# A change to a kernel

A Trainium2 kernel in Tile for eight cores. Each change is traced through the code before it is run; then its result is given, and at the end why.

## The inputs

From the reference program:

~~~python
kernel_name = 'mk_flamingo_gated_d1_seqx_r4_1efb4c'
~~~

The reference program's inputs, by name, type and shape, before any split over the cores:

~~~text
x: bfloat16 [8, 256, 512]
ctx_512: bfloat16 [8, 256, 128]
g_xattn: bfloat16 [1]
g_ffn: bfloat16 [1]
L0_xattn_q_norm_w: bfloat16 [512]
L0_xattn_k_norm_w: bfloat16 [128]
L0_xattn_w_out: bfloat16 [512, 512]
L0_ffn_A: bfloat16 [64, 16, 512]
L0_ffn_B: bfloat16 [64, 512, 16]
L0_ffn_W: bfloat16 [512, 512]
L0_ffn_bias: bfloat16 [512]
~~~

## The kernel

This version passes the check below.

~~~python
import math
import numpy as np
import ml_dtypes
import concourse.bass as bass
import concourse.tile as tile
from concourse import mybir
from concourse.libnrt import PhysicalAddress, get_dma_mask_from_physical, logical_to_physical_core_id
BF = mybir.dt.bfloat16
F32 = mybir.dt.float32
ALU = mybir.AluOpType
ACTF = mybir.ActivationFunctionType
AX = mybir.AxisListType
T = 256
C = 512
NT = 2
HD = 32
NEG = -1e30
def input_shard_spec():
    ax = ("core_a", "core_b", "hbm")
    return {"x": (ax, None, None), "ctx_512": (ax, None, None)}
def _consts():
    inv = 1.0 / 10000.0 ** (np.arange(0, HD, 2, dtype=np.float32) / HD)
    fr = np.outer(np.arange(T, dtype=np.float32), inv)
    emb = np.concatenate([fr, fr], -1)
    cos, sin = np.cos(emb), np.sin(emb)
    sgn = np.concatenate([-np.ones(16), np.ones(16)])
    sin = sin * sgn[None]
    cos = cos.reshape(NT, 128, HD).transpose(1, 0, 2).reshape(128, NT * HD)
    sin = sin.reshape(NT, 128, HD).transpose(1, 0, 2).reshape(128, NT * HD)
    p = np.arange(128)
    ident = np.eye(128)
    mq = np.where(p[None, :] > p[:, None], NEG, 0.0)
    mk = mq.T.copy()
    bd = (p[:, None] // 64 == p[None, :] // 64) / 16.0
    ff = (p[:, None] % 64 == np.arange(64)[None, :]) * 1.0
    ones = np.ones((128, 32))
    parts = dict(cos=cos, sin=sin, ident=ident, mq=mq, mk=mk, bd=bd, ff=ff, ones=ones)
    off, o = {}, 0
    for k, v in parts.items():
        off[k] = (o, v.shape[1])
        o += v.shape[1]
    arr = np.concatenate(list(parts.values()), 1).astype(ml_dtypes.bfloat16)
    return arr, off
def kernel(tc, ins, outs):
    nc = tc.nc
    x, ctx = ins["x"], ins["ctx_512"]
    wo_d, A_d, B_d, W_d = (ins[k][:] for k in ("L0_xattn_w_out", "L0_ffn_A", "L0_ffn_B", "L0_ffn_W"))
    out = outs[0][:]
    carr, coff = _consts()
    cdram = nc.inline_tensor(carr)
    X = mybir.AxisListType.X
    import contextlib
    with contextlib.ExitStack() as st:
        sb = st.enter_context(tc.sbuf_pool(name="sb", bufs=1))
        wk = st.enter_context(tc.sbuf_pool(name="wk", bufs=2))
        pt_pool = st.enter_context(tc.sbuf_pool(name="ptp", bufs=6))
        big = st.enter_context(tc.psum_pool(name="big", bufs=3))
        one = st.enter_context(tc.psum_pool(name="one", bufs=2))
        x_sb = sb.tile([128, NT, C], BF, name="x_sb")
        cst = sb.tile([128, carr.shape[1]], BF, name="cst")
        ctx_sb = sb.tile([128, NT, 128], BF, name="ctx_sb")
        qw = sb.tile([128, C], BF, name="qw")
        kw = sb.tile([128, 128], BF, name="kw")
        g2 = sb.tile([128, 2], BF, name="g2")
        bias_b = sb.tile([128, C], BF, name="bias_b")
        w_sb = sb.tile([128, 4, C], BF, name="w_sb")
        wo_sb = sb.tile([128, 4, C], BF, name="wo_sb")
        A_sb = sb.tile([128, 8, C], BF, name="A_sb")
        B_sb = sb.tile([128, 8200], BF, name="B_sb")
        nc.sync.dma_start(out=x_sb[:], in_=x[0].rearrange("(t p) c -> p t c", p=128))
        nc.sync.dma_start(out=ctx_sb[:], in_=ctx[0].rearrange("(t p) c -> p t c", p=128))
        nc.sync.dma_start(out=cst[:], in_=cdram[:, :])
        nc.scalar.dma_start(out=qw[:], in_=ins["L0_xattn_q_norm_w"][:].partition_broadcast(128))
        nc.scalar.dma_start(out=kw[:], in_=ins["L0_xattn_k_norm_w"][:].partition_broadcast(128))
        wo_nat = sb.tile([128, 4, C], BF, name="wo_nat")
        nc.sync.dma_start(out=wo_nat[:], in_=wo_d.rearrange("(a p) e -> p a e", p=128))
        nc.sync.dma_start(out=g2[:, 0:1], in_=ins["g_xattn"][:].partition_broadcast(128))
        nc.sync.dma_start(out=g2[:, 1:2], in_=ins["g_ffn"][:].partition_broadcast(128))
        Av = A_d.rearrange("a (rh r8) h -> rh a r8 h", rh=2)
        nc.sync.dma_start(out=A_sb[0:64], in_=Av[0])
        nc.sync.dma_start(out=A_sb[64:128], in_=Av[1])
        nc.sync.dma_start(out=w_sb[:], in_=W_d.rearrange("(a p) e -> p a e", p=128))
        nc.sync.dma_start(out=bias_b[:], in_=ins["L0_ffn_bias"][:].partition_broadcast(128))
        Bv = B_d.rearrange("a j r -> a (j r)")
        nc.gpsimd.dma_start(out=B_sb[0:64, 8:8200], in_=Bv)
        nc.gpsimd.dma_start(out=B_sb[64:128, 0:8192], in_=Bv)
        def cc(name):
            o, n = coff[name]
            return cst[:, o : o + n]
        ident, bd, ff, ones = cc("ident"), cc("bd"), cc("ff"), cc("ones")
        cosv = cc("cos").rearrange("p (t d) -> p t d", t=NT)
        sinv = cc("sin").rearrange("p (t d) -> p t d", t=NT)
        bcst = sb.tile([128, 2], F32, name="bcst")
        nc.vector.memset(bcst[:, 0:1], 1e-10)
        nc.vector.memset(bcst[:, 1:2], 1e-5)
        ssq = sb.tile([128, NT], F32, name="ssq")
        junk = sb.tile([128, 128], BF, name="junk")
        for t in range(NT):
            nc.scalar.activation(junk[:], ctx_sb[:, t, :], ACTF.Square, accum_out=ssq[:, t : t + 1])
        rk = sb.tile([128, NT], F32, name="rk")
        nc.scalar.activation(rk[:], ssq[:], ACTF.Ln, scale=1.0 / 128, bias=bcst[:, 1:2])
        nc.scalar.activation(rk[:], rk[:], ACTF.Exp, scale=-0.5)
        tg = sb.tile([128, 2], F32, name="tg")
        nc.scalar.activation(tg[:], g2[:], ACTF.Exp, scale=2.0)
        nc.vector.tensor_scalar(tg[:], tg[:], 1.0, None, ALU.add)
        nc.vector.reciprocal(tg[:], tg[:])
        nc.vector.tensor_scalar(tg[:], tg[:], -2.0, 1.0, ALU.mult, ALU.add)
        def bc(ap, shape):
            return ap.to_broadcast(shape) if hasattr(ap, "to_broadcast") else ap.broadcast_to(shape)
        def tables(w, nh, name):
            cw = sb.tile([128, NT, nh * HD], BF, name="c" + name)
            sw = sb.tile([128, NT, nh * HD], BF, name="s" + name)
            w3 = w.rearrange("p (h d) -> p h d", d=HD)
            w4 = w.rearrange("p (h s d) -> p h s d", s=2, d=16)
            for t in range(NT):
                nc.gpsimd.tensor_tensor(
                    cw[:, t, :].rearrange("p (h d) -> p h d", d=HD),
                    w3,
                    cosv[:, t, :].unsqueeze(1).broadcast_to([128, nh, HD]),
                    ALU.mult,
                )
                so = sw[:, t, :].rearrange("p (h s d) -> p h s d", s=2, d=16)
                for s in range(2):
                    nc.gpsimd.tensor_tensor(
                        so[:, :, s, :],
                        w4[:, :, 1 - s, :],
                        sinv[:, t, s * 16 : s * 16 + 16].unsqueeze(1).broadcast_to([128, nh, 16]),
                        ALU.mult,
                    )
            return cw, sw
        ckw, skw = tables(kw[:], 4, "kw")
        cqw, sqw = tables(qw[:], 16, "qw")
        kn = sb.tile([128, NT, 128], BF, name="kn")
        for t in range(NT):
            nc.vector.tensor_scalar(kn[:, t, :], ctx_sb[:, t, :], rk[:, t : t + 1], None, ALU.mult)
        k1 = sb.tile([128, NT, 128], BF, name="k1")
        k2 = sb.tile([128, NT, 128], BF, name="k2")
        kr = sb.tile([128, NT, 128], BF, name="kr")
        nc.vector.tensor_tensor(k1[:], kn[:], ckw[:], ALU.mult)
        for s in range(2):
            v = lambda a: a[:].rearrange("p t (h s d) -> p (t h) s d", s=2, d=16)
            nc.vector.tensor_tensor(v(k2)[:, :, s, :], v(kn)[:, :, 1 - s, :], v(skw)[:, :, s, :], ALU.mult)
        nc.vector.tensor_tensor(kr[:], k1[:], k2[:], ALU.add)
        kT = sb.tile([128, NT * 128], BF, name="kT")
        psk = one.tile([128, 1024], BF, name="tp")
        for t in range(NT):
            nc.tensor.transpose(psk[:, t * 128 : t * 128 + 128], kr[:, t, :], ident)
        nc.scalar.copy(kT[:], psk[:, 0:256])
        qT = sb.tile([128, NT, 4, 128], BF, name="qT")
        for t in range(NT):
            st6 = wk.tile([128, 6], F32, name="st6")
            mv_ = wk.tile([128, 2], F32, name="mv_")
            r = wk.tile([128, 1], F32, name="r")
            nc.vector.bn_stats(st6[:], x_sb[:, t, :])
            nc.vector.bn_aggr(mv_[:], st6[:])
            nc.scalar.activation(r[:], mv_[:, 1:2], ACTF.Ln, scale=1.0 + 1e-5, bias=bcst[:, 0:1])
            nc.scalar.activation(r[:], r[:], ACTF.Exp, scale=-0.5)
            q = wk.tile([128, C], BF, name="q")
            q1 = wk.tile([128, C], BF, name="q1")
            q2 = wk.tile([128, C], BF, name="q2")
            qr = wk.tile([128, C], BF, name="qr")
            nc.vector.tensor_scalar(q[:], x_sb[:, t, :], mv_[:, 0:1], r[:], ALU.subtract, ALU.mult)
            nc.vector.tensor_tensor(q1[:], q[:], cqw[:, t, :], ALU.mult)
            v = lambda a: a.rearrange("p (h s d) -> p h s d", s=2, d=16)
            for s in range(2):
                nc.vector.tensor_tensor(v(q2[:])[:, :, s, :], v(q[:])[:, :, 1 - s, :], v(sqw[:, t, :])[:, :, s, :], ALU.mult)
            vin = lambda a: a[:].rearrange("p (c n d) -> p c n d", c=4, n=4)
            vout = qr[:].rearrange("p (n c d) -> p c n d", c=4, n=4)
            nc.vector.tensor_tensor(vout, vin(q1), vin(q2), ALU.add)
            psq = one.tile([128, 1024], BF, name="tp")
            for n in range(4):
                nc.tensor.transpose(psq[:, n * 128 : n * 128 + 128], qr[:, n * 128 : n * 128 + 128], ident)
            nc.scalar.copy(qT[:, t].rearrange("p n q -> p (n q)"), psq[:, 0:512])
        for a in range(4):
            nc.gpsimd.tensor_copy(
                wo_sb[:, a, :].rearrange("p (n c d) -> p c n d", n=4, c=4),
                wo_nat[:, a, :].rearrange("p (c n d) -> p c n d", c=4, n=4),
            )
        woT = sb.tile([128, 4, C], BF, name="woT")
        for n2 in range(2):
            ps = one.tile([128, 1024], BF, name="tp")
            for k in range(2):
                n = n2 * 2 + k
                for jc in range(4):
                    src = wo_sb[:, jc, n * 128 : n * 128 + 128]
                    nc.tensor.transpose(ps[:, k * 512 + jc * 128 : k * 512 + jc * 128 + 128], src, ident)
            nc.scalar.activation(woT[:, n2 * 2 : n2 * 2 + 2, :].rearrange("p a b -> p (a b)"), ps[:], ACTF.Copy, scale=tg[:, 0:1])
        AT = sb.tile([128, 4, 8, 128], BF, name="AT")
        for hc in range(4):
            ps = one.tile([128, 1024], BF, name="tp")
            for r8 in range(8):
                nc.tensor.transpose(ps[:, r8 * 128 : r8 * 128 + 128], A_sb[:, r8, hc * 128 : hc * 128 + 128], ident)
            nc.vector.tensor_copy(AT[:, hc].rearrange("p a b -> p (a b)"), ps[:])
        WT = sb.tile([128, 4, C], BF, name="WT")
        for h2 in range(2):
            ps = one.tile([128, 1024], BF, name="tp")
            for k in range(2):
                hc = h2 * 2 + k
                for jc in range(4):
                    nc.tensor.transpose(ps[:, k * 512 + jc * 128 : k * 512 + jc * 128 + 128], w_sb[:, jc, hc * 128 : hc * 128 + 128], ident)
            nc.scalar.copy(WT[:, h2 * 2 : h2 * 2 + 2, :].rearrange("p a b -> p (a b)"), ps[:])
        tgb = sb.tile([128, C], F32, name="tgb")
        nc.gpsimd.tensor_scalar(tgb[:], bias_b[:], tg[:, 1:2], None, ALU.mult)
        mq4 = cc("mq").unsqueeze(1)
        mk4 = cc("mk").unsqueeze(1).broadcast_to([128, 4, 128])
        scale = 1.0 / math.sqrt(HD)
        mine = sb.tile([128, NT, C], BF, name="mine")
        nm = sb.tile([128, NT, 16], BF, name="nm")
        for t in range(NT):
            nk = (t + 1) * 128
            hb = 8 if t == 0 else 4
            for i in range(16 // hb):
                psA = big.tile([128, hb, nk], F32, name="big")
                for b in range(2):
                    m = hb // 2
                    nc.tensor.matmul(
                        psA[:, b * m : b * m + m, t * 128 : t * 128 + 128],
                        ident,
                        mq4.broadcast_to([128, m, 128]),
                        start=True,
                        stop=False,
                        skip_group_check=True,
                    )
                for h in range(hb):
                    c, n = divmod(i * hb + h, 4)
                    nc.tensor.matmul(
                        psA[:, h, :],
                        qT[32 * c : 32 * c + 32, t, n, :],
                        kT[32 * c : 32 * c + 32, 0:nk],
                        start=False,
                        stop=True,
                        skip_group_check=True,
                    )
                nc.vector.tensor_reduce(nm[:, t, i * hb : i * hb + hb], psA[:], X, ALU.max, negate=True)
            units = [(c, kt) for c in range(4) for kt in range(t + 1)]
            pts = {}
            for u in range(0, len(units), 2):
                psS = big.tile([128, 2, 4, 128], F32, name="big")
                PT = pt_pool.tile([128, 2, 4, 128], BF, name="PT")
                for k in range(2):
                    c, kt = units[u + k]
                    nc.tensor.matmul(psS[:, k], kT[32 * c : 32 * c + 32, kt * 128 : kt * 128 + 128], qT[32 * c : 32 * c + 32, t, :, :], start=True, stop=False, skip_group_check=True)
                    if kt == t:
                        nc.tensor.matmul(psS[:, k], ident, mk4, start=False, stop=False, skip_group_check=True)
                    for n in range(4):
                        nc.tensor.matmul(psS[:, k, n, :], nm[:, t, c * 4 + n : c * 4 + n + 1].broadcast_to([128, 128]), ident, start=False, stop=True, skip_group_check=True)
                    pts[c, kt] = PT[:, k].rearrange("p n q -> p (n q)")
                nc.scalar.activation(PT[:].rearrange("p a n q -> p (a n q)"), psS[:].rearrange("p a n q -> p (a n q)"), ACTF.Exp, scale=scale)
            psO = big.tile([128, 2, 512], F32, name="big")
            for c in range(4):
                for kt in range(t + 1):
                    for w in range(2):
                        lhs = ctx_sb[:, kt, 32 * c : 32 * c + 32] if w == 0 else ones
                        nc.tensor.matmul(psO[32 * c : 32 * c + 32, w, :], lhs, pts[c, kt], start=kt == 0, stop=kt == t, skip_group_check=True, tile_position=(0, 32 * c))
            rs = wk.tile([128, 512], F32, name="rs")
            nc.scalar.activation(rs[:], psO[:, 1, :], ACTF.Ln)
            nc.scalar.activation(rs[:], rs[:], ACTF.Exp, scale=-1.0)
            OT = wk.tile([128, 4, 128], BF, name="OT")
            nc.vector.tensor_tensor(OT[:].rearrange("p n q -> p (n q)"), psO[:, 0, :], rs[:], ALU.mult)
            psX = one.tile([128, 512], F32, name="tp")
            for n in range(4):
                nc.tensor.matmul(psX[:], OT[:, n, :], woT[:, n, :], start=n == 0, stop=n == 3)
            x2 = wk.tile([128, C], F32, name="x2")
            s2 = wk.tile([128, 1], F32, name="s2")
            nc.vector.scalar_tensor_tensor(x2[:], psX[:], 1.0, x_sb[:, t, :], ALU.mult, ALU.add, accum_out=s2[:])
            xc = wk.tile([128, C], BF, name="xc")
            nc.vector.tensor_scalar(xc[:], x2[:], 512.0, s2[:], ALU.mult, ALU.subtract)
            x2b = wk.tile([128, C], F32, name="x2b")
            nc.gpsimd.tensor_tensor(x2b[:], x2[:], tgb[:], ALU.add)
            r2 = wk.tile([128, 1], F32, name="r2")
            junk2 = wk.tile([128, C], BF, name="junk2")
            nc.scalar.activation(junk2[:], xc[:], ACTF.Square, scale=1.0 / 512, accum_out=r2[:])
            nc.scalar.activation(r2[:], r2[:], ACTF.Ln, scale=1.0 / 512, bias=bcst[:, 1:2])
            nc.scalar.activation(r2[:], r2[:], ACTF.Exp, scale=-0.5)
            nc.vector.tensor_scalar(r2[:], r2[:], tg[:, 1:2], 1.0 / 512, ALU.mult, ALU.mult)
            psx = one.tile([128, 1024], BF, name="tp")
            for hc in range(4):
                nc.tensor.transpose(psx[:, hc * 128 : hc * 128 + 128], xc[:, hc * 128 : hc * 128 + 128], ident)
            xT = wk.tile([128, 4, 128], BF, name="xT")
            nc.vector.tensor_copy(xT[:].rearrange("p a b -> p (a b)"), psx[:, 0:512])
            psV = big.tile([128, 8, 128], F32, name="big")
            for r8 in range(8):
                for hc in range(4):
                    nc.tensor.matmul(psV[:, r8, :], AT[:, hc, r8, :], xT[:, hc, :], start=hc == 0, stop=hc == 3)
            sq = wk.tile([128, 8, 128], BF, name="sq")
            nc.scalar.activation(sq[:].rearrange("p a b -> p (a b)"), psV[:].rearrange("p a b -> p (a b)"), ACTF.Square, scale=1.0 / 512)
            psN = one.tile([128, 64], F32, name="tp")
            for r8 in range(8):
                nc.tensor.matmul(psN[:], sq[:, r8, :], ff, start=r8 == 0, stop=r8 == 7)
            top = wk.tile([128, 8], F32, name="top")
            nc.vector.max(top[:], psN[:])
            mask = wk.tile([128, 2, 64], BF, name="mask")
            nc.vector.tensor_scalar(mask[:], psN[:].unsqueeze(1).broadcast_to([128, 2, 64]), top[:, 3:4], None, ALU.is_ge)
            psM = one.tile([128, 128], F32, name="tp")
            nc.tensor.matmul(psM[:], mask[:].rearrange("p a b -> p (a b)"), ident)
            mE = wk.tile([128, 128], BF, name="mE")
            nc.vector.tensor_copy(mE[:], psM[:])
            mE8 = mE[:].unsqueeze(1).broadcast_to([128, 8, 128])
            mv = wk.tile([128, 8, 128], BF, name="mv")
            nc.vector.tensor_tensor(mv[:], psV[:], mE8, ALU.mult)
            psE = big.tile([128, 8, 128], F32, name="big")
            for k in range(2):
                nc.tensor.matmul(psE[:, k * 4 : k * 4 + 4, :], bd, mv[:, k * 4 : k * 4 + 4, :])
            u = wk.tile([128, 8, 128], BF, name="u")
            nc.vector.tensor_tensor(u[:], psE[:], mE8, ALU.mult)
            psF = one.tile([128, 512], F32, name="tp")
            for hc in range(4):
                nc.tensor.matmul(psF[:], xT[:, hc, :], WT[:, hc, :], start=hc == 0, stop=False)
            Bs = B_sb[:, 8:8200].rearrange("p (j r) -> p j r", r=16)
            for r8 in range(8):
                nc.tensor.matmul(psF[:], u[:, r8, :], Bs[:, :, r8], start=False, stop=r8 == 7)
            nc.vector.scalar_tensor_tensor(mine[:, t, :], psF[:], r2[:], x2b[:], ALU.mult, ALU.add)
        recv = sb.tile([128, 8, NT, C], BF, name="recv")
        outv = out.rearrange("r (t p) c -> p r t c", p=128)
        with tc.collective(replica_groups=[list(range(8))], shared_outs=[recv[:]], sems=1) as col:
            for arm in tc.SwitchCoreId([mybir.EngineType.Pool], n=128):
                rank = arm.logical % 8
                dst_phys = logical_to_physical_core_id(arm.logical - rank, arm.node_id_4, trn_type="TRN2")
                pa = PhysicalAddress.from_phys(dst_phys, node_id=arm.node_id_4)
                mask_ = get_dma_mask_from_physical(arm.pa.phys, dst_phys)
                if rank != 0:
                    eng = [e for e in range(16) if mask_ >> e & 1]
                    col.remote_dma(recv[:, rank], mine[:], remote_sem=col.sems[0], pid=pa.pnc, routing_id=pa.rid, dma_engine_mask=sum(1 << e for e in eng[:8]))
                else:
                    col.wait_entry_barrier(synchronizes=[recv[:]])
                    col.wait_inc(col.sems[0], 7 * 8, acquire=[recv[:]])
                    nc.gpsimd.dma_start(out=outv[:, 1:8], in_=recv[:, 1:8])
                    nc.gpsimd.dma_start(out=outv[:, 0], in_=mine[:])
~~~

## The check

Each version is built for the chip and then run in the instruction-level simulator with its race detector on. The run must end, and the outputs must be finite and agree with the reference within bounds. A version can fail by a data race, a semaphore race, a deadlock, NaN or inf, wrong values, a read of memory that it has not written, or a refusal by the build. The simulator fills memory that was never written with NaN and refuses most reads of bytes that still belong to an earlier tile. Tile gives a tile its slot at its first write; tiles of one tag take their slots in the order in which the code first writes them, while other ready work may be reordered; a deadlock over slots is found when the kernel is built.

## Change 1, to the kernel above

~~~diff
--- before.py
+++ after.py
@@ -1,3 +1,4 @@
+import contextlib
 import math
 import numpy as np
 import ml_dtypes
@@ -9,12 +10,12 @@
 F32 = mybir.dt.float32
 ALU = mybir.AluOpType
 ACTF = mybir.ActivationFunctionType
-AX = mybir.AxisListType
+ENG = mybir.EngineType
 T = 256
 C = 512
 NT = 2
 HD = 32
-NEG = -1e30
+EPS = 1e-5
 def input_shard_spec():
     ax = ("core_a", "core_b", "hbm")
     return {"x": (ax, None, None), "ctx_512": (ax, None, None)}
@@ -29,12 +30,9 @@
     sin = sin.reshape(NT, 128, HD).transpose(1, 0, 2).reshape(128, NT * HD)
     p = np.arange(128)
     ident = np.eye(128)
-    mq = np.where(p[None, :] > p[:, None], NEG, 0.0)
-    mk = mq.T.copy()
     bd = (p[:, None] // 64 == p[None, :] // 64) / 16.0
     ff = (p[:, None] % 64 == np.arange(64)[None, :]) * 1.0
-    ones = np.ones((128, 32))
-    parts = dict(cos=cos, sin=sin, ident=ident, mq=mq, mk=mk, bd=bd, ff=ff, ones=ones)
+    parts = dict(cos=cos, sin=sin, ident=ident, bd=bd, ff=ff)
     off, o = {}, 0
     for k, v in parts.items():
         off[k] = (o, v.shape[1])
@@ -48,14 +46,11 @@
     out = outs[0][:]
     carr, coff = _consts()
     cdram = nc.inline_tensor(carr)
-    X = mybir.AxisListType.X
-    import contextlib
     with contextlib.ExitStack() as st:
         sb = st.enter_context(tc.sbuf_pool(name="sb", bufs=1))
         wk = st.enter_context(tc.sbuf_pool(name="wk", bufs=2))
-        pt_pool = st.enter_context(tc.sbuf_pool(name="ptp", bufs=6))
-        big = st.enter_context(tc.psum_pool(name="big", bufs=3))
-        one = st.enter_context(tc.psum_pool(name="one", bufs=2))
+        big = st.enter_context(tc.psum_pool(name="big", bufs=2))
+        one = st.enter_context(tc.psum_pool(name="one", bufs=4))
         x_sb = sb.tile([128, NT, C], BF, name="x_sb")
         cst = sb.tile([128, carr.shape[1]], BF, name="cst")
         ctx_sb = sb.tile([128, NT, 128], BF, name="ctx_sb")
@@ -67,199 +62,191 @@
         wo_sb = sb.tile([128, 4, C], BF, name="wo_sb")
         A_sb = sb.tile([128, 8, C], BF, name="A_sb")
         B_sb = sb.tile([128, 8200], BF, name="B_sb")
-        nc.sync.dma_start(out=x_sb[:], in_=x[0].rearrange("(t p) c -> p t c", p=128))
+        mine = [sb.tile([128, C], BF, name=f"mine{t}") for t in range(NT)]
+        recv = [sb.tile([128, 8, C], BF, name=f"recv{t}") for t in range(NT)]
+        outv = out.rearrange("r (t p) c -> p r t c", p=128)
+        st.enter_context(tc.manual_schedule())
+        xv = x[0].rearrange("(t p) c -> p t c", p=128)
         nc.sync.dma_start(out=ctx_sb[:], in_=ctx[0].rearrange("(t p) c -> p t c", p=128))
-        nc.sync.dma_start(out=cst[:], in_=cdram[:, :])
-        nc.scalar.dma_start(out=qw[:], in_=ins["L0_xattn_q_norm_w"][:].partition_broadcast(128))
+        nc.scalar.dma_start(out=cst[:], in_=cdram[:, :])
+        nc.sync.dma_start(out=x_sb[:, 0], in_=xv[:, 0])
         nc.scalar.dma_start(out=kw[:], in_=ins["L0_xattn_k_norm_w"][:].partition_broadcast(128))
-        wo_nat = sb.tile([128, 4, C], BF, name="wo_nat")
-        nc.sync.dma_start(out=wo_nat[:], in_=wo_d.rearrange("(a p) e -> p a e", p=128))
-        nc.sync.dma_start(out=g2[:, 0:1], in_=ins["g_xattn"][:].partition_broadcast(128))
-        nc.sync.dma_start(out=g2[:, 1:2], in_=ins["g_ffn"][:].partition_broadcast(128))
+        nc.sync.dma_start(out=qw[:], in_=ins["L0_xattn_q_norm_w"][:].partition_broadcast(128))
+        nc.scalar.dma_start(out=g2[:, 0:1], in_=ins["g_xattn"][:].partition_broadcast(128))
+        nc.sync.dma_start(out=x_sb[:, 1], in_=xv[:, 1])
+        nc.sync.dma_start(out=wo_sb[:], in_=wo_d.rearrange("(a p) e -> p a e", p=128))
         Av = A_d.rearrange("a (rh r8) h -> rh a r8 h", rh=2)
         nc.sync.dma_start(out=A_sb[0:64], in_=Av[0])
         nc.sync.dma_start(out=A_sb[64:128], in_=Av[1])
+        nc.sync.dma_start(out=g2[:, 1:2], in_=ins["g_ffn"][:].partition_broadcast(128))
         nc.sync.dma_start(out=w_sb[:], in_=W_d.rearrange("(a p) e -> p a e", p=128))
         nc.sync.dma_start(out=bias_b[:], in_=ins["L0_ffn_bias"][:].partition_broadcast(128))
         Bv = B_d.rearrange("a j r -> a (j r)")
-        nc.gpsimd.dma_start(out=B_sb[0:64, 8:8200], in_=Bv)
-        nc.gpsimd.dma_start(out=B_sb[64:128, 0:8192], in_=Bv)
+        nc.sync.dma_start(out=B_sb[0:64, 8:8200], in_=Bv)
+        nc.sync.dma_start(out=B_sb[64:128, 0:8192], in_=Bv)
         def cc(name):
             o, n = coff[name]
             return cst[:, o : o + n]
-        ident, bd, ff, ones = cc("ident"), cc("bd"), cc("ff"), cc("ones")
+        ident, bd, ff = cc("ident"), cc("bd"), cc("ff")
         cosv = cc("cos").rearrange("p (t d) -> p t d", t=NT)
         sinv = cc("sin").rearrange("p (t d) -> p t d", t=NT)
-        bcst = sb.tile([128, 2], F32, name="bcst")
-        nc.vector.memset(bcst[:, 0:1], 1e-10)
-        nc.vector.memset(bcst[:, 1:2], 1e-5)
+        nc.scalar.preload_act_table_set("exp_and_others")
+        npw = sb.tile([128, 3], F32, name="npw")
+        nc.gpsimd.memset(npw[:, 0:2], -0.5)
+        nc.gpsimd.memset(npw[:, 2:3], -1.0)
+        def rsqrt(dst, src, a, b):
+            nc.gpsimd.tensor_scalar(dst, src, a, b, ALU.mult, ALU.add)
+            nc.gpsimd.tensor_tensor(dst, dst, npw[:, 0 : dst.shape[1]], ALU.pow)
+        krz = sb.tile([128, NT, 4, 128], BF, name="krz")
+        vau = sb.tile([128, NT, 4, 34], BF, name="vau")
+        nc.gpsimd.memset(krz[:], 0.0)
+        nc.gpsimd.memset(vau[:, :, :, 32:34], 1.0)
+        def flat(ap):
+            n = len(ap.shape)
+            return ap if n == 2 else ap.rearrange("p a b -> p (a b)") if n == 3 else ap.rearrange("p a b c -> p (a b c)")
         ssq = sb.tile([128, NT], F32, name="ssq")
         junk = sb.tile([128, 128], BF, name="junk")
+        rk = sb.tile([128, NT], F32, name="rk")
         for t in range(NT):
             nc.scalar.activation(junk[:], ctx_sb[:, t, :], ACTF.Square, accum_out=ssq[:, t : t + 1])
-        rk = sb.tile([128, NT], F32, name="rk")
-        nc.scalar.activation(rk[:], ssq[:], ACTF.Ln, scale=1.0 / 128, bias=bcst[:, 1:2])
-        nc.scalar.activation(rk[:], rk[:], ACTF.Exp, scale=-0.5)
-        tg = sb.tile([128, 2], F32, name="tg")
-        nc.scalar.activation(tg[:], g2[:], ACTF.Exp, scale=2.0)
-        nc.vector.tensor_scalar(tg[:], tg[:], 1.0, None, ALU.add)
-        nc.vector.reciprocal(tg[:], tg[:])
-        nc.vector.tensor_scalar(tg[:], tg[:], -2.0, 1.0, ALU.mult, ALU.add)
-        def bc(ap, shape):
-            return ap.to_broadcast(shape) if hasattr(ap, "to_broadcast") else ap.broadcast_to(shape)
-        def tables(w, nh, name):
-            cw = sb.tile([128, NT, nh * HD], BF, name="c" + name)
-            sw = sb.tile([128, NT, nh * HD], BF, name="s" + name)
-            w3 = w.rearrange("p (h d) -> p h d", d=HD)
-            w4 = w.rearrange("p (h s d) -> p h s d", s=2, d=16)
-            for t in range(NT):
-                nc.gpsimd.tensor_tensor(
-                    cw[:, t, :].rearrange("p (h d) -> p h d", d=HD),
-                    w3,
-                    cosv[:, t, :].unsqueeze(1).broadcast_to([128, nh, HD]),
-                    ALU.mult,
+        rsqrt(rk[:], ssq[:], 1.0 / 128, EPS)
+        SC = 1.0 / math.sqrt(HD)
+        def rot(dst, src, sn, nh):
+            v = lambda a: a.rearrange("p h (s d) -> p h s d", s=2)
+            for s in range(2):
+                nc.vector.tensor_tensor(
+                    v(dst)[:, :, s, :], v(src)[:, :, 1 - s, :], sn[:, s * 16 : s * 16 + 16].unsqueeze(1).broadcast_to([128, nh, 16]), ALU.mult
                 )
-                so = sw[:, t, :].rearrange("p (h s d) -> p h s d", s=2, d=16)
-                for s in range(2):
-                    nc.gpsimd.tensor_tensor(
-                        so[:, :, s, :],
-                        w4[:, :, 1 - s, :],
-                        sinv[:, t, s * 16 : s * 16 + 16].unsqueeze(1).broadcast_to([128, nh, 16]),
-                        ALU.mult,
-                    )
-            return cw, sw
-        ckw, skw = tables(kw[:], 4, "kw")
-        cqw, sqw = tables(qw[:], 16, "qw")
-        kn = sb.tile([128, NT, 128], BF, name="kn")
-        for t in range(NT):
-            nc.vector.tensor_scalar(kn[:, t, :], ctx_sb[:, t, :], rk[:, t : t + 1], None, ALU.mult)
-        k1 = sb.tile([128, NT, 128], BF, name="k1")
-        k2 = sb.tile([128, NT, 128], BF, name="k2")
-        kr = sb.tile([128, NT, 128], BF, name="kr")
-        nc.vector.tensor_tensor(k1[:], kn[:], ckw[:], ALU.mult)
-        for s in range(2):
-            v = lambda a: a[:].rearrange("p t (h s d) -> p (t h) s d", s=2, d=16)
-            nc.vector.tensor_tensor(v(k2)[:, :, s, :], v(kn)[:, :, 1 - s, :], v(skw)[:, :, s, :], ALU.mult)
-        nc.vector.tensor_tensor(kr[:], k1[:], k2[:], ALU.add)
-        kT = sb.tile([128, NT * 128], BF, name="kT")
-        psk = one.tile([128, 1024], BF, name="tp")
-        for t in range(NT):
-            nc.tensor.transpose(psk[:, t * 128 : t * 128 + 128], kr[:, t, :], ident)
-        nc.scalar.copy(kT[:], psk[:, 0:256])
+        kn = sb.tile([128, NT, 4, 32], BF, name="kn")
+        k1 = sb.tile([128, NT, 4, 32], BF, name="k1")
+        k2 = sb.tile([128, NT, 4, 32], BF, name="k2")
+        kTz = sb.tile([128, NT, 4, 128], BF, name="kTz")
+        def k_path():
+            for t in range(NT):
+                nc.vector.scalar_tensor_tensor(
+                    kn[:, t].rearrange("p a b -> p (a b)"), ctx_sb[:, t, :], rk[:, t : t + 1], kw[:], ALU.mult, ALU.mult
+                )
+            nc.vector.tensor_tensor(k1[:], kn[:], cosv.unsqueeze(2).broadcast_to([128, NT, 4, HD]), ALU.mult)
+            for t in range(NT):
+                rot(k2[:, t], kn[:, t], sinv[:, t], 4)
+            for t in range(NT):
+                kout = krz[:, t].rearrange("p a b -> p (a b)")
+                kout = bass_diag(kout)
+                nc.vector.tensor_tensor(kout, k1[:, t], k2[:, t], ALU.add)
+        def bass_diag(ap):
+            return ap_diag(ap)
+        def ap_diag(ap):
+            v = ap.rearrange("p (x d) -> p x d", d=32)
+            return v[:, 0:16:5, :]
+        def k_T():
+            ps = one.tile([128, 1024], BF, name="tp")
+            for t in range(NT):
+                for c in range(4):
+                    nc.tensor.transpose(ps[:, (t * 4 + c) * 128 : (t * 4 + c) * 128 + 128], krz[:, t, c, :], ident)
+            for t in range(NT):
+                nc.scalar.copy(kTz[:, t].rearrange("p a b -> p (a b)"), ps[:, t * 512 : t * 512 + 512])
         qT = sb.tile([128, NT, 4, 128], BF, name="qT")
-        for t in range(NT):
+        qr_ = {}
+        def q_path(t):
             st6 = wk.tile([128, 6], F32, name="st6")
             mv_ = wk.tile([128, 2], F32, name="mv_")
             r = wk.tile([128, 1], F32, name="r")
             nc.vector.bn_stats(st6[:], x_sb[:, t, :])
             nc.vector.bn_aggr(mv_[:], st6[:])
-            nc.scalar.activation(r[:], mv_[:, 1:2], ACTF.Ln, scale=1.0 + 1e-5, bias=bcst[:, 0:1])
-            nc.scalar.activation(r[:], r[:], ACTF.Exp, scale=-0.5)
-            q = wk.tile([128, C], BF, name="q")
-            q1 = wk.tile([128, C], BF, name="q1")
-            q2 = wk.tile([128, C], BF, name="q2")
+            rsqrt(r[:], mv_[:, 1:2], 1.0 + EPS, EPS * EPS)
+            q = wk.tile([128, 16, HD], BF, name="q")
+            qn = wk.tile([128, 16, HD], BF, name="qn")
+            q1 = wk.tile([128, 16, HD], BF, name="q1")
+            q2 = wk.tile([128, 16, HD], BF, name="q2")
             qr = wk.tile([128, C], BF, name="qr")
-            nc.vector.tensor_scalar(q[:], x_sb[:, t, :], mv_[:, 0:1], r[:], ALU.subtract, ALU.mult)
-            nc.vector.tensor_tensor(q1[:], q[:], cqw[:, t, :], ALU.mult)
-            v = lambda a: a.rearrange("p (h s d) -> p h s d", s=2, d=16)
-            for s in range(2):
-                nc.vector.tensor_tensor(v(q2[:])[:, :, s, :], v(q[:])[:, :, 1 - s, :], v(sqw[:, t, :])[:, :, s, :], ALU.mult)
-            vin = lambda a: a[:].rearrange("p (c n d) -> p c n d", c=4, n=4)
+            f = lambda a: a[:].rearrange("p h d -> p (h d)")
+            nc.vector.tensor_scalar(f(q), x_sb[:, t, :], mv_[:, 0:1], r[:], ALU.subtract, ALU.mult)
+            nc.vector.tensor_tensor(f(qn), f(q), qw[:], ALU.mult)
+            nc.vector.tensor_tensor(q1[:], qn[:], cosv[:, t, :].unsqueeze(1).broadcast_to([128, 16, HD]), ALU.mult)
+            rot(q2[:], qn[:], sinv[:, t], 16)
+            vin = lambda a: a[:].rearrange("p (c n) d -> p c n d", c=4)
             vout = qr[:].rearrange("p (n c d) -> p c n d", c=4, n=4)
             nc.vector.tensor_tensor(vout, vin(q1), vin(q2), ALU.add)
-            psq = one.tile([128, 1024], BF, name="tp")
+            qr_[t] = qr
+        def q_T(t):
+            ps = one.tile([128, 1024], BF, name="tp")
             for n in range(4):
-                nc.tensor.transpose(psq[:, n * 128 : n * 128 + 128], qr[:, n * 128 : n * 128 + 128], ident)
-            nc.scalar.copy(qT[:, t].rearrange("p n q -> p (n q)"), psq[:, 0:512])
-        for a in range(4):
-            nc.gpsimd.tensor_copy(
-                wo_sb[:, a, :].rearrange("p (n c d) -> p c n d", n=4, c=4),
-                wo_nat[:, a, :].rearrange("p (c n d) -> p c n d", c=4, n=4),
-            )
+                nc.tensor.transpose(ps[:, n * 128 : n * 128 + 128], qr_[t][:, n * 128 : n * 128 + 128], ident)
+            nc.scalar.copy(qT[:, t].rearrange("p n q -> p (n q)"), ps[:, 0:512])
+        tg = sb.tile([128, 2], F32, name="tg")
+        def tanh_g(i):
+            s = tg[:, i : i + 1]
+            nc.scalar.activation(s, g2[:, i : i + 1], ACTF.Exp, scale=2.0)
+            nc.gpsimd.tensor_scalar(s, s, 1.0, None, ALU.add)
+            nc.gpsimd.tensor_tensor(s, s, npw[:, 2:3], ALU.pow)
+            nc.gpsimd.tensor_scalar(s, s, -2.0, 1.0, ALU.mult, ALU.add)
         woT = sb.tile([128, 4, C], BF, name="woT")
-        for n2 in range(2):
-            ps = one.tile([128, 1024], BF, name="tp")
-            for k in range(2):
-                n = n2 * 2 + k
+        AT = sb.tile([128, 4, 8, 128], BF, name="AT")
+        WT = sb.tile([128, 4, C], BF, name="WT")
+        tgb = sb.tile([128, C], F32, name="tgb")
+        def tr_sq(src, k2, evac):
+            ps = one.tile([128, 1024], BF, name="tp")
+            for k in range(2):
                 for jc in range(4):
-                    src = wo_sb[:, jc, n * 128 : n * 128 + 128]
-                    nc.tensor.transpose(ps[:, k * 512 + jc * 128 : k * 512 + jc * 128 + 128], src, ident)
-            nc.scalar.activation(woT[:, n2 * 2 : n2 * 2 + 2, :].rearrange("p a b -> p (a b)"), ps[:], ACTF.Copy, scale=tg[:, 0:1])
-        AT = sb.tile([128, 4, 8, 128], BF, name="AT")
-        for hc in range(4):
+                    nc.tensor.transpose(
+                        ps[:, k * 512 + jc * 128 : k * 512 + jc * 128 + 128], src[:, jc, (k2 * 2 + k) * 128 : (k2 * 2 + k) * 128 + 128], ident
+                    )
+            evac(ps)
+        def wo_T(k2):
+            def evac(ps):
+                nc.scalar.activation(woT[:, k2 * 2 : k2 * 2 + 2, :].rearrange("p a b -> p (a b)"), ps[:], ACTF.Copy, scale=tg[:, 0:1])
+            tr_sq(wo_sb, k2, evac)
+        def W_T(k2):
+            tr_sq(w_sb, k2, lambda ps: nc.vector.tensor_copy(WT[:, k2 * 2 : k2 * 2 + 2, :].rearrange("p a b -> p (a b)"), ps[:]))
+        def A_T(hc, eng):
             ps = one.tile([128, 1024], BF, name="tp")
             for r8 in range(8):
                 nc.tensor.transpose(ps[:, r8 * 128 : r8 * 128 + 128], A_sb[:, r8, hc * 128 : hc * 128 + 128], ident)
-            nc.vector.tensor_copy(AT[:, hc].rearrange("p a b -> p (a b)"), ps[:])
-        WT = sb.tile([128, 4, C], BF, name="WT")
-        for h2 in range(2):
-            ps = one.tile([128, 1024], BF, name="tp")
-            for k in range(2):
-                hc = h2 * 2 + k
-                for jc in range(4):
-                    nc.tensor.transpose(ps[:, k * 512 + jc * 128 : k * 512 + jc * 128 + 128], w_sb[:, jc, hc * 128 : hc * 128 + 128], ident)
-            nc.scalar.copy(WT[:, h2 * 2 : h2 * 2 + 2, :].rearrange("p a b -> p (a b)"), ps[:])
-        tgb = sb.tile([128, C], F32, name="tgb")
-        nc.gpsimd.tensor_scalar(tgb[:], bias_b[:], tg[:, 1:2], None, ALU.mult)
-        mq4 = cc("mq").unsqueeze(1)
-        mk4 = cc("mk").unsqueeze(1).broadcast_to([128, 4, 128])
-        scale = 1.0 / math.sqrt(HD)
-        mine = sb.tile([128, NT, C], BF, name="mine")
-        nm = sb.tile([128, NT, 16], BF, name="nm")
-        for t in range(NT):
-            nk = (t + 1) * 128
-            hb = 8 if t == 0 else 4
-            for i in range(16 // hb):
-                psA = big.tile([128, hb, nk], F32, name="big")
-                for b in range(2):
-                    m = hb // 2
+            dst = AT[:, hc].rearrange("p a b -> p (a b)")
+            if eng == "v":
+                nc.vector.tensor_copy(dst, ps[:])
+            else:
+                nc.scalar.copy(dst, ps[:])
+        PT = sb.tile([128, 3, 4, 4, 128], BF, name="PT")
+        def S_pair(t, kt, cp):
+            u = t + kt
+            ps = big.tile([128, 2, 512], F32, name="big")
+            for k in range(2):
+                c = cp * 2 + k
+                nc.tensor.matmul(ps[:, k], kTz[:, kt, c, :], qT[:, t, :, :], start=True, stop=True)
+            dst = PT[:, u, cp * 2 : cp * 2 + 2]
+            nc.scalar.activation(dst.rearrange("p a n q -> p (a n q)"), flat(ps[:]), ACTF.Exp, scale=SC)
+            if kt == t:
+                for k in range(2):
+                    d = PT[:, u, cp * 2 + k]
+                    nc.gpsimd.affine_select(d, d, [[0, 4], [1, 128]], ALU.is_ge, 0.0, base=0, channel_multiplier=-1)
+        X_ = {}
+        def PV(t):
+            pso = [one.tile([128, 8, 64], F32, name="tp") for _ in range(2)]
+            for h in range(16):
+                c, n = divmod(h, 4)
+                for kt in range(t + 1):
                     nc.tensor.matmul(
-                        psA[:, b * m : b * m + m, t * 128 : t * 128 + 128],
-                        ident,
-                        mq4.broadcast_to([128, m, 128]),
-                        start=True,
-                        stop=False,
-                        skip_group_check=True,
+                        pso[h // 8][:, h % 8, 0:33], PT[:, t + kt, c, n, :], vau[:, kt, c, 0:33], start=kt == 0, stop=kt == t, skip_group_check=True
                     )
-                for h in range(hb):
-                    c, n = divmod(i * hb + h, 4)
-                    nc.tensor.matmul(
-                        psA[:, h, :],
-                        qT[32 * c : 32 * c + 32, t, n, :],
-                        kT[32 * c : 32 * c + 32, 0:nk],
-                        start=False,
-                        stop=True,
-                        skip_group_check=True,
-                    )
-                nc.vector.tensor_reduce(nm[:, t, i * hb : i * hb + hb], psA[:], X, ALU.max, negate=True)
-            units = [(c, kt) for c in range(4) for kt in range(t + 1)]
-            pts = {}
-            for u in range(0, len(units), 2):
-                psS = big.tile([128, 2, 4, 128], F32, name="big")
-                PT = pt_pool.tile([128, 2, 4, 128], BF, name="PT")
-                for k in range(2):
-                    c, kt = units[u + k]
-                    nc.tensor.matmul(psS[:, k], kT[32 * c : 32 * c + 32, kt * 128 : kt * 128 + 128], qT[32 * c : 32 * c + 32, t, :, :], start=True, stop=False, skip_group_check=True)
-                    if kt == t:
-                        nc.tensor.matmul(psS[:, k], ident, mk4, start=False, stop=False, skip_group_check=True)
-                    for n in range(4):
-                        nc.tensor.matmul(psS[:, k, n, :], nm[:, t, c * 4 + n : c * 4 + n + 1].broadcast_to([128, 128]), ident, start=False, stop=True, skip_group_check=True)
-                    pts[c, kt] = PT[:, k].rearrange("p n q -> p (n q)")
-                nc.scalar.activation(PT[:].rearrange("p a n q -> p (a n q)"), psS[:].rearrange("p a n q -> p (a n q)"), ACTF.Exp, scale=scale)
-            psO = big.tile([128, 2, 512], F32, name="big")
-            for c in range(4):
-                for kt in range(t + 1):
-                    for w in range(2):
-                        lhs = ctx_sb[:, kt, 32 * c : 32 * c + 32] if w == 0 else ones
-                        nc.tensor.matmul(psO[32 * c : 32 * c + 32, w, :], lhs, pts[c, kt], start=kt == 0, stop=kt == t, skip_group_check=True, tile_position=(0, 32 * c))
-            rs = wk.tile([128, 512], F32, name="rs")
-            nc.scalar.activation(rs[:], psO[:, 1, :], ACTF.Ln)
-            nc.scalar.activation(rs[:], rs[:], ACTF.Exp, scale=-1.0)
+            O = wk.tile([128, 16, HD], BF, name="O")
+            rs = wk.tile([128, 16, 1], F32, name="rs")
+            for b in range(2):
+                nc.vector.reciprocal(rs[:, b * 8 : b * 8 + 8], pso[b][:, :, 32:33])
+                nc.vector.tensor_tensor(
+                    O[:, b * 8 : b * 8 + 8, :], pso[b][:, :, 0:32], rs[:, b * 8 : b * 8 + 8].broadcast_to([128, 8, HD]), ALU.mult
+                )
+            ps = one.tile([128, 1024], BF, name="tp")
+            for i in range(4):
+                nc.tensor.transpose(ps[:, i * 128 : i * 128 + 128], O[:, i * 4 : i * 4 + 4, :].rearrange("p h d -> p (h d)"), ident)
             OT = wk.tile([128, 4, 128], BF, name="OT")
-            nc.vector.tensor_tensor(OT[:].rearrange("p n q -> p (n q)"), psO[:, 0, :], rs[:], ALU.mult)
+            nc.scalar.copy(flat(OT[:]), ps[:, 0:512])
+            X_[t] = dict(OT=OT)
+        def outproj(t):
+            d = X_[t]
             psX = one.tile([128, 512], F32, name="tp")
-            for n in range(4):
-                nc.tensor.matmul(psX[:], OT[:, n, :], woT[:, n, :], start=n == 0, stop=n == 3)
+            for i in range(4):
+                nc.tensor.matmul(psX[:], d["OT"][:, i, :], woT[:, i, :], start=i == 0, stop=i == 3)
             x2 = wk.tile([128, C], F32, name="x2")
             s2 = wk.tile([128, 1], F32, name="s2")
             nc.vector.scalar_tensor_tensor(x2[:], psX[:], 1.0, x_sb[:, t, :], ALU.mult, ALU.add, accum_out=s2[:])
@@ -267,62 +254,131 @@
             nc.vector.tensor_scalar(xc[:], x2[:], 512.0, s2[:], ALU.mult, ALU.subtract)
             x2b = wk.tile([128, C], F32, name="x2b")
             nc.gpsimd.tensor_tensor(x2b[:], x2[:], tgb[:], ALU.add)
+            ps = one.tile([128, 1024], BF, name="tp")
+            for hc in range(4):
+                nc.tensor.transpose(ps[:, hc * 128 : hc * 128 + 128], xc[:, hc * 128 : hc * 128 + 128], ident)
+            xT = wk.tile([128, 4, 128], BF, name="xT")
+            nc.vector.tensor_copy(flat(xT[:]), ps[:, 0:512])
+            d.update(x2b=x2b, xT=xT, xc=xc)
+        def r2_path(t):
+            d = X_[t]
             r2 = wk.tile([128, 1], F32, name="r2")
             junk2 = wk.tile([128, C], BF, name="junk2")
-            nc.scalar.activation(junk2[:], xc[:], ACTF.Square, scale=1.0 / 512, accum_out=r2[:])
-            nc.scalar.activation(r2[:], r2[:], ACTF.Ln, scale=1.0 / 512, bias=bcst[:, 1:2])
-            nc.scalar.activation(r2[:], r2[:], ACTF.Exp, scale=-0.5)
-            nc.vector.tensor_scalar(r2[:], r2[:], tg[:, 1:2], 1.0 / 512, ALU.mult, ALU.mult)
-            psx = one.tile([128, 1024], BF, name="tp")
-            for hc in range(4):
-                nc.tensor.transpose(psx[:, hc * 128 : hc * 128 + 128], xc[:, hc * 128 : hc * 128 + 128], ident)
-            xT = wk.tile([128, 4, 128], BF, name="xT")
-            nc.vector.tensor_copy(xT[:].rearrange("p a b -> p (a b)"), psx[:, 0:512])
+            nc.scalar.activation(junk2[:], d["xc"][:], ACTF.Square, scale=1.0 / 512, accum_out=r2[:])
+            rsqrt(r2[:], r2[:], 1.0 / 512, EPS)
+            nc.gpsimd.tensor_scalar(r2[:], r2[:], 1.0 / 512, tg[:, 1:2], ALU.mult, ALU.mult)
+            d["r2"] = r2
+        def vecs(t):
+            d = X_[t]
             psV = big.tile([128, 8, 128], F32, name="big")
+            sq = wk.tile([128, 8, 128], BF, name="sq")
+            vb = wk.tile([128, 8, 128], BF, name="vb")
             for r8 in range(8):
                 for hc in range(4):
-                    nc.tensor.matmul(psV[:, r8, :], AT[:, hc, r8, :], xT[:, hc, :], start=hc == 0, stop=hc == 3)
-            sq = wk.tile([128, 8, 128], BF, name="sq")
-            nc.scalar.activation(sq[:].rearrange("p a b -> p (a b)"), psV[:].rearrange("p a b -> p (a b)"), ACTF.Square, scale=1.0 / 512)
+                    nc.tensor.matmul(psV[:, r8, :], AT[:, hc, r8, :], d["xT"][:, hc, :], start=hc == 0, stop=hc == 3, skip_group_check=True)
+                if r8 % 4 == 3:
+                    g = slice(r8 - 3, r8 + 1)
+                    nc.scalar.activation(flat(sq[:, g]), flat(psV[:, g]), ACTF.Square, scale=1.0 / 512)
+            nc.scalar.copy(flat(vb[:]), flat(psV[:]))
+            d.update(sq=sq, vb=vb)
+        def route(t):
+            d = X_[t]
             psN = one.tile([128, 64], F32, name="tp")
             for r8 in range(8):
-                nc.tensor.matmul(psN[:], sq[:, r8, :], ff, start=r8 == 0, stop=r8 == 7)
+                nc.tensor.matmul(psN[:], d["sq"][:, r8, :], ff, start=r8 == 0, stop=r8 == 7)
             top = wk.tile([128, 8], F32, name="top")
             nc.vector.max(top[:], psN[:])
             mask = wk.tile([128, 2, 64], BF, name="mask")
             nc.vector.tensor_scalar(mask[:], psN[:].unsqueeze(1).broadcast_to([128, 2, 64]), top[:, 3:4], None, ALU.is_ge)
-            psM = one.tile([128, 128], F32, name="tp")
-            nc.tensor.matmul(psM[:], mask[:].rearrange("p a b -> p (a b)"), ident)
+            psM = one.tile([128, 128], BF, name="tp")
+            nc.tensor.transpose(psM[:], mask[:].rearrange("p a b -> p (a b)"), ident)
             mE = wk.tile([128, 128], BF, name="mE")
             nc.vector.tensor_copy(mE[:], psM[:])
-            mE8 = mE[:].unsqueeze(1).broadcast_to([128, 8, 128])
+            d["mE"] = mE
             mv = wk.tile([128, 8, 128], BF, name="mv")
-            nc.vector.tensor_tensor(mv[:], psV[:], mE8, ALU.mult)
-            psE = big.tile([128, 8, 128], F32, name="big")
-            for k in range(2):
-                nc.tensor.matmul(psE[:, k * 4 : k * 4 + 4, :], bd, mv[:, k * 4 : k * 4 + 4, :])
-            u = wk.tile([128, 8, 128], BF, name="u")
-            nc.vector.tensor_tensor(u[:], psE[:], mE8, ALU.mult)
+            for k in range(2):
+                g = slice(k * 4, k * 4 + 4)
+                nc.vector.tensor_tensor(mv[:, g], d["vb"][:, g], mE[:].unsqueeze(1).broadcast_to([128, 4, 128]), ALU.mult)
+            d["mv"] = mv
+        def base(t):
+            d = X_[t]
             psF = one.tile([128, 512], F32, name="tp")
             for hc in range(4):
-                nc.tensor.matmul(psF[:], xT[:, hc, :], WT[:, hc, :], start=hc == 0, stop=False)
-            Bs = B_sb[:, 8:8200].rearrange("p (j r) -> p j r", r=16)
+                nc.tensor.matmul(psF[:], d["xT"][:, hc, :], WT[:, hc, :], start=hc == 0, stop=False)
+            d["psF"] = psF
+        Bs = B_sb[:, 8:8200].rearrange("p (j r) -> p j r", r=16)
+        def delta(t):
+            d = X_[t]
+            psE = big.tile([128, 8, 128], F32, name="big")
+            u = wk.tile([128, 8, 128], BF, name="u")
+            for k in range(2):
+                g = slice(k * 4, k * 4 + 4)
+                nc.tensor.matmul(psE[:, g, :], bd, d["mv"][:, g, :])
+            for k in range(2):
+                g = slice(k * 4, k * 4 + 4)
+                nc.vector.tensor_tensor(u[:, g], psE[:, g], d["mE"][:].unsqueeze(1).broadcast_to([128, 4, 128]), ALU.mult)
             for r8 in range(8):
-                nc.tensor.matmul(psF[:], u[:, r8, :], Bs[:, :, r8], start=False, stop=r8 == 7)
-            nc.vector.scalar_tensor_tensor(mine[:, t, :], psF[:], r2[:], x2b[:], ALU.mult, ALU.add)
-        recv = sb.tile([128, 8, NT, C], BF, name="recv")
-        outv = out.rearrange("r (t p) c -> p r t c", p=128)
-        with tc.collective(replica_groups=[list(range(8))], shared_outs=[recv[:]], sems=1) as col:
-            for arm in tc.SwitchCoreId([mybir.EngineType.Pool], n=128):
+                nc.tensor.matmul(d["psF"][:], u[:, r8, :], Bs[:, :, r8], start=False, stop=r8 == 7)
+        def final(t):
+            d = X_[t]
+            nc.vector.scalar_tensor_tensor(mine[t][:], d["psF"][:], d["r2"][:], d["x2b"][:], ALU.mult, ALU.add)
+        def send(col, t):
+            for arm in tc.SwitchCoreId([ENG.Pool, ENG.SP], n=128):
                 rank = arm.logical % 8
                 dst_phys = logical_to_physical_core_id(arm.logical - rank, arm.node_id_4, trn_type="TRN2")
                 pa = PhysicalAddress.from_phys(dst_phys, node_id=arm.node_id_4)
                 mask_ = get_dma_mask_from_physical(arm.pa.phys, dst_phys)
                 if rank != 0:
                     eng = [e for e in range(16) if mask_ >> e & 1]
-                    col.remote_dma(recv[:, rank], mine[:], remote_sem=col.sems[0], pid=pa.pnc, routing_id=pa.rid, dma_engine_mask=sum(1 << e for e in eng[:8]))
+                    col.remote_dma(
+                        recv[t][:, rank], mine[t][:], remote_sem=col.sems[t], pid=pa.pnc, routing_id=pa.rid, dma_engine_mask=sum(1 << e for e in eng[:8])
+                    )
                 else:
-                    col.wait_entry_barrier(synchronizes=[recv[:]])
-                    col.wait_inc(col.sems[0], 7 * 8, acquire=[recv[:]])
-                    nc.gpsimd.dma_start(out=outv[:, 1:8], in_=recv[:, 1:8])
-                    nc.gpsimd.dma_start(out=outv[:, 0], in_=mine[:])
+                    col.wait_entry_barrier(synchronizes=[recv[t][:]])
+                    nc.sync.dma_start(out=outv[:, 0, t], in_=mine[t][:])
+                    col.wait_inc(col.sems[t], 7 * 8, acquire=[recv[t][:]])
+                    nc.sync.dma_start(out=outv[:, 1:8, t], in_=recv[t][:, 1:8])
+        with tc.collective(replica_groups=[list(range(8))], shared_outs=[r[:] for r in recv], sems=2) as col:
+            k_path()
+            for t in range(NT):
+                nc.gpsimd.tensor_copy(vau[:, t, :, 0:32], ctx_sb[:, t, :].rearrange("p (c d) -> p c d", d=HD))
+            q_path(0)
+            k_T()
+            q_T(0)
+            tanh_g(0)
+            S_pair(0, 0, 0)
+            q_path(1)
+            S_pair(0, 0, 1)
+            q_T(1)
+            wo_T(0)
+            wo_T(1)
+            PV(0)
+            S_pair(1, 0, 0)
+            S_pair(1, 0, 1)
+            A_T(0, "v")
+            A_T(1, "v")
+            tanh_g(1)
+            nc.gpsimd.tensor_scalar(tgb[:], bias_b[:], tg[:, 1:2], None, ALU.mult)
+            outproj(0)
+            A_T(2, "v")
+            A_T(3, "v")
+            S_pair(1, 1, 0)
+            vecs(0)
+            S_pair(1, 1, 1)
+            W_T(0)
+            W_T(1)
+            r2_path(0)
+            route(0)
+            PV(1)
+            base(0)
+            outproj(1)
+            delta(0)
+            final(0)
+            vecs(1)
+            r2_path(1)
+            send(col, 0)
+            base(1)
+            route(1)
+            delta(1)
+            final(1)
+            send(col, 1)
~~~

### Trace

1. Hunks in order.
- Constants: `mq`, `mk`, `ones`, `NEG`, `AX`, `X` leave; `EPS`, `ENG` arrive.
- Pools: `ptp` goes; `big` has 2 slots, `one` has 4.
- `mine` and `recv` become two tiles each, and `tc.manual_schedule()` is entered.
- Loads: queues and order change; `x_sb` loads in halves; `wo` goes straight into `wo_sb`; B moves to SP.
- Norms: Ln/Exp become Pool `pow` with `npw`.
- K path: zero-padded `krz`, `kTz`. V: `vau` with ones columns.
- Scores: no row max, mask by `affine_select`, one tile `PT`.
- PV: query-major output with a sum column, then transposes.
- Feed-forward: split into functions, with `vb` and a BF `psM`.
- Collective: encloses compute, two semaphores, two sends on Pool and SP.

2. Removed names. Do any reads survive? `cc` is called for `cos`, `sin`, `ident`, `bd`, `ff` only, all still in `parts`. `bcst` has no reader left, since no Ln remains. `contextlib` is imported at the top. Closed.

3. PSUM space. `big` tiles are `[128, 2, 512]` or `[128, 8, 128]` F32, 4096 bytes, two banks; 2 slots use 4 banks. `one` tiles are at most 2048 bytes (`[128, 1024]` BF, `[128, 512]` F32, `[128, 8, 64]` F32); 4 slots use 4 banks. The sum is the 8 banks that the Trainium skill (PSUM — Partial Sum Buffer) gives.

4. Slots of `tp` under fixed order: can a long-lived tile block its own release? `psF` from `base(0)` lives until `final(0)`. Between them `outproj(1)` takes `psX` and `ps`. Three of four slots are live, and the last two are evacuated in `outproj(1)`. `PV(1)` before it takes `pso[0]`, `pso[1]`, `ps`, all read inside `PV`. After `final(0)`, `base(1)` holds one and `route(1)` takes `psN`, `psM`; even in rotation the fourth tile after `psF(0)` starts after its release. Each `big` tile is consumed in its function. No cycle. Each `wk` tag is written once per t, twice in all, with two slots.

5. K layout. `krz[:, t]` flattens to 512 columns, viewed as 16 blocks of 32; `v[:, 0:16:5, :]` picks blocks 0, 5, 10, 15. Block 5c is tile c, columns 32c to 32c+31. The rest is zero from `nc.gpsimd.memset(krz[:], 0.0)`, issued before. Transposing `krz[:, t, c, :]` puts head c's data on partitions 32c..32c+31 and zeros elsewhere. `qr` is laid out `(n c d)`, so `qT[:, t, n]` has partitions (c d). The 128-row contraction keeps only head c. Eight transposes at `(t * 4 + c) * 128` fill 1024 columns exactly. Correct.

6. Rotary and weights. Old: q·(w·cos), plus swapped q times swapped w times sin. New: `qn` is q·w, then cos and `rot` with `1 - s`. The products are the same up to rounding. For k, `scalar_tensor_tensor` gives ctx·rk·kw, also the same.

7. Norm arithmetic. `rsqrt(r[:], mv_[:, 1:2], 1.0 + EPS, EPS * EPS)` gives (1.00001·var + 1e-10)^-0.5, the old formula. `rk` uses 1/128 and 1e-5, as before; `npw[:, 0:2]` matches its two columns. `tanh_g` is 1 − 2/(e^{2g}+1), with `npw[:, 2:3]` = −1. All bases are positive, so `pow` gives no NaN. These operands are all in SBUF, so Pool may touch them. Whether the builder takes `ALU.pow` on Pool is not stated; the Trainium skill does not say.

8. Scores. `S_pair` writes `ps[:, k]`, one bank each, start and stop both true: key on partition, (n, q) on columns. The output view is `[128, 512]` and the moving view `[128, 4, 128]`: equal counts of 512, differing ranks. Whether the builder objects is not shown; the element order agrees. `u = t + kt` gives 0, 1, 2 for (0,0), (1,0), (1,1), so the three PT blocks are distinct.

9. Can exp overflow without the max? A layernormed row has norm about 22.6 and an RMS-normed key row about 11.3, so with weights near 1 the score is at most about 256/5.66 = 45. e^45 is about 3.5e19, inside bf16 and F32 range. The denominator includes the diagonal term, at least e^-45. Finite for weights of that size; the drawn weights are not shown.

10. Mask. `[[0, 4], [1, 128]]` with multiplier −1 evaluates q − k and keeps values ≥ 0, so keys later than the query become 0. It applies only for `kt == t`; the fill is finite, and `PV` reads PT through tracked dependences.

11. PV accumulation. `start=kt == 0` for each of 8 heads in one bank clears written bits over the whole bank. For t=1, head h runs kt=0 then kt=1 back to back, so its group closes before head h+1 starts. The page cited in step 3 states that only bits are cleared and data stays. Columns 0:33 are written; the reads are 0:32 and 32:33. `vau` column 32 is the 1.0 memset and 0:32 the copy, issued before `PV(0)`. Each Vector multiply has one PSUM input. `O` is indexed by h = 4c + n, natural order, so unpermuted `wo_sb` is right: the first transpose of `O` holds heads 0..3, e 0..127, matched by `woT[:, 0]`.

12. Residual path. `tanh_g(0)` precedes `wo_T`; `tgb` is written before `outproj(0)`, which reads it. `x2`, `xc` are unchanged. `r2` is (sum/512 + 1e-5)^-0.5 times tg/512, as before.

13. Feed-forward. In `vecs`, Square reads r8 0..3 (bank 0) while PE fills bank 1: different banks, so no collision. `vb` rounds psV to bf16 before a 0/1 mask, the same rounding as the old `mv`. `psM` in BF is a transpose of a bf16 mask, 128 even unit-step columns, the form that lands each element at its place. `delta` reads `d["mv"]`, `d["mE"]`, set in `route`; `base` precedes `delta` for both t.

14. B view. The halves are placed at offset 8 and 0, and `Bs` starts at 8; the last read is column 8 + 511·16 + 7 = 8191, written in both halves.

15. Sends. Each `remote_dma` carries an 8-engine mask and increments `col.sems[t]`; rank 0 waits for 7·8 = 56 per semaphore. Separate semaphores mean t=1 arrivals cannot satisfy the t=0 wait. Each sender reads `mine[t][:]` after `final(t)`.

16. Does rank 0 block while others need it? After `send(col, 0)` the code issues no Pool or SP work until `send(col, 1)`: `base`, `route`, `delta`, `final` use PE and Vector. No sender waits on rank 0's result. The read of `recv[t]` is on SP, while the wait's engine is not printed; `acquire=[recv[t][:]]` names the tile, and SP is in the switch's engine list, giving Tile the edge. `wait_entry_barrier` is called twice, with different tiles; its internals are not printed, so a fault there would rest on unseen lines.

17. Output views. `outv[:, 0, t]` is (p, c) and `outv[:, 1:8, t]` is (p, 7, c), matching `mine[t]` and `recv[t][:, 1:8]`; rows are disjoint and complete across both t.

18. Weighing. No wrong index, open slot cycle or unwritten read was found. The riskiest new access is rank 0's SP read of `recv[0]` inside a two-engine switch, closed by `col.wait_inc(col.sems[t], 7 * 8, acquire=[recv[t][:]])`. The residual risk is builder acceptance: Pool `pow`, the doubled entry barrier, view ranks. The forecast is a pass.

Verdict before the run: it passes the check (chance of passing: 72 in 100).

### Result

The version passed the check.

## Why change 1 passed

A near version read memory that it had not written, or went out of bounds:

~~~text
concourse.bass_interp.WorkerFailure: Worker process crashed during simulation: 1 (exit code 1), 2 (exit code 1), 3 (exit code 1), 4 (exit code 1), 5 (exit code 1), 6 (exit code 1), 7 (exit code 1), 8 (exit code 1)
Worker 1 raised RuntimeError: Attempt to read data for sbuf tensor tgb_163 (id: 36) accessed memory that's uninitialized
(The other workers' errors are in this exception's `raised`, and on stderr.)
~~~

From that version to this one:

~~~diff
--- before.py
+++ after.py
@@ -358,9 +358,9 @@
             A_T(0, "v")
             A_T(1, "v")
+            tanh_g(1)
+            nc.gpsimd.tensor_scalar(tgb[:], bias_b[:], tg[:, 1:2], None, ALU.mult)
             outproj(0)
             A_T(2, "v")
             A_T(3, "v")
-            tanh_g(1)
-            nc.gpsimd.tensor_scalar(tgb[:], bias_b[:], tg[:, 1:2], None, ALU.mult)
             S_pair(1, 1, 0)
             vecs(0)
~~~

The near version broke at the handover of `tgb`. It is filled once, by `nc.gpsimd.tensor_scalar(tgb[:], bias_b[:], tg[:, 1:2], None, ALU.mult)`, and read first in `outproj(0)`, by `nc.gpsimd.tensor_tensor(x2b[:], x2[:], tgb[:], ALU.add)`. The passing version calls `tanh_g(1)` and this multiply just before `outproj(0)`. The gate column is then ready for the multiply, and `tgb` is ready for the add.

The near version has the same instructions, but places those two calls after `outproj(0)`, `A_T(2, "v")` and `A_T(3, "v")`. The add then stands before any write of `tgb`. A dependence follows the order in which the code traces accesses, so the later write can only wait for that read; it cannot supply it. The message names `tgb_163` as uninitialized, and `tgb` has no earlier reader than this add, so the pair is certain although no instruction id is printed.

The gate column itself was not at fault there: `r2_path(0)` and `r2_path(1)`, its other readers, still followed `tanh_g(1)`.

The rule comes from the message and the order of calls in the code: a tile that the core's own instructions fill, as `tgb` is, must be written, in traced order, before its first read by an instruction such as this add. In the original kernel `tgb` was computed before the loop over `t`.

On a chip. No chip run of this version is shown, and a pass in the simulator leaves that open.

The trace in hindsight. The forecast was right. Step 12 decided it: "`tgb` is written before `outproj(0)`, which reads it" names exactly the order that the near version lacks. The final step called rank 0's read of `recv[0]` the riskiest access; the near version's failure came at `tgb`.

The run settles the doubts of steps 7, 8 and 16: the build takes Pool `ALU.pow`, the views of differing rank and two `wait_entry_barrier` calls. Step 16 left the wait's engine open; `wait_inc` by default executes on none, and the later read of the tile in `acquire=` waits. Step 9 guessed at weights near 1; the outputs were finite with the drawn ones, and larger weights were not run.

To carry over. When a kernel is recut into functions whose calls fix the order, list for each shared tile the call that first writes it and the call that first reads it, including tiles like `tgb` that are read through a closure and never passed as an argument.
